# A change to a kernel

A Trainium2 kernel in Tile. Each change is traced through the code before it is run; then its result is given, and at the end why.

## The inputs

From the reference program:

~~~python
kernel_name = 'mk_prb_d1_jaxref_r4_4aa810'
~~~

The reference program's inputs, by name, type and shape:

~~~text
L0_attn_hidden_states: float32 [4, 1024, 512]
L0_attn_Wq: float32 [512, 2048]
L0_attn_bq: float32 [2048]
L0_attn_Wcmp: float32 [512, 1]
L0_attn_bcmp: float32 [1]
L0_attn_Wk: float32 [512, 128]
L0_attn_bk: float32 [128]
L0_attn_Wv: float32 [512, 128]
L0_attn_bv: float32 [128]
L0_attn_Wlk: float32 [512, 2048]
L0_attn_blk: float32 [2048]
L0_attn_Wlv: float32 [512, 2048]
L0_attn_blv: float32 [2048]
L0_attn_qn_w: float32 [128]
L0_attn_kn_w: float32 [128]
L0_attn_Wo: float32 [2048, 512]
L0_attn_bo: float32 [512]
L0_ffn_input2: float32 [512, 512]
L0_ffn_scale: float32 []
L0_ffn_scale1: float32 []
~~~

## The kernel

This version passes the check below. Lines that stand in the diff are not repeated here, as marked.

~~~python
import math
from contextlib import ExitStack
import numpy as np
import concourse.bass as bass
import concourse.tile as tile
from concourse import mybir
from concourse.bass import ds, ts
from concourse.masks import make_identity
from concourse._compat import with_exitstack
F32 = mybir.dt.float32
BF16 = mybir.dt.bfloat16
U32 = mybir.dt.uint32
AF = mybir.ActivationFunctionType
ALU = mybir.AluOpType
AX = mybir.AxisListType
P = 128
D = 128
RATIO = 4
ROPE = 64
HALF = ROPE // 2
BLK = 32
NB = P // BLK
EPS_LN = 1e-5
EPS_RMS = 1e-6
NEG = -1e30
TAKEN = 3e38
TAKEN_FROM = 1e38
FP8_MIN_NORMAL = 2.0**-6
FP8_OVERFLOW = 1.1 * 2.0**119
@with_exitstack
def kernel_body(
    ctx: ExitStack,
    tc: tile.TileContext,
    hidden: bass.AP,
    Wq: bass.AP,
    bq: bass.AP,
    Wcmp: bass.AP,
    bcmp: bass.AP,
    Wk: bass.AP,
    bk: bass.AP,
    Wv: bass.AP,
    bv: bass.AP,
    Wlk: bass.AP,
    blk: bass.AP,
    Wlv: bass.AP,
    blv: bass.AP,
    qn_w: bass.AP,
    kn_w: bass.AP,
    Wo: bass.AP,
    bo: bass.AP,
    input2: bass.AP,
    scale: bass.AP,
    scale1: bass.AP,
    rope: bass.AP,
    rows: bass.AP,
    out: bass.AP,
):
    nc = tc.nc
    B, S, HID = hidden.shape
    NH = Wq.shape[1] // D
    KK = HID // P
    NCH = S // P
    NU = NH // 2
    NE = P // RATIO
    NT = B * NCH
    assert S // RATIO <= 2 * P and NU == 8 and HID == 512
    const = ctx.enter_context(tc.tile_pool(name="const", bufs=1))
    work = ctx.enter_context(tc.tile_pool(name="work", bufs=2))
    dram = ctx.enter_context(tc.tile_pool(name="dram", bufs=2, space=bass.MemoryType.DRAM))
    psum = ctx.enter_context(tc.tile_pool(name="psum", bufs=2, space=bass.MemoryType.PSUM))
# ... lines 71 to 79 stand in the diff
        xt = work.tile([P, HID], F32, tag="x", name=f"x_{t}", bufs=3)
        nc.sync.dma_start(xt, hidden[b, ts(c, P), :])
        x_tiles[t] = xt
    def load_angles(t):
        c = t % NCH
        cs = work.tile([P, ROPE], F32, tag="cs", name=f"cs_{t}")
        nc.sync.dma_start(cs, rope[ts(c, P), :])
        cse = work.tile([NE, ROPE], F32, tag="cse", name=f"cse_{t}")
        nc.sync.dma_start(
# ... lines 89 to 200 stand in the diff
            m.bitcast(U32), v.bitcast(U32), 0x7F800000, None, ALU.bitwise_and
# ... lines 202 to 241 stand in the diff
        nc.gpsimd.tensor_scalar(r, ss, mul, eps, ALU.mult, ALU.add)
        nc.gpsimd.tensor_tensor(r, r, nhalf[: ss.shape[0], 0:n], ALU.pow)
        return r
    def square_sum(acc, src, name):
        junk = work.tile([P, D], BF16, tag="junk", name=f"junk_{name}", bufs=1)
        nc.scalar.activation(junk[: src.shape[0]], src, AF.Square, accum_out=acc)
    def rotate(th, cs, nh, a, name):
        p = th.shape[0]
        a = a.rearrange("p (h t f) -> p h t f", h=nh, t=2)
        bb = work.tile([P, 4, 2, HALF], F32, tag="ropeb", name=f"rb_{name}", bufs=1)
        bb = bb[:p, 0:nh]
        x12 = th[:, :, 0:ROPE].rearrange("p h (t f) -> p h t f", t=2)
        def wide(v):
            return v.unsqueeze(1).unsqueeze(1).to_broadcast([p, nh, 2, HALF])
        nc.gpsimd.tensor_tensor(bb, x12, wide(cs[:, HALF:ROPE]), ALU.mult)
        nc.vector.tensor_tensor(a, x12, wide(cs[:, 0:HALF]), ALU.mult)
        nc.vector.tensor_tensor(x12[:, :, 0, :], a[:, :, 0, :], bb[:, :, 1, :], ALU.subtract)
        nc.vector.tensor_tensor(x12[:, :, 1, :], a[:, :, 1, :], bb[:, :, 0, :], ALU.add)
    entries = {}
    chunks = {}
    def chunk_prep(t):
        b, c = divmod(t, NCH)
        xt = x_tiles[t]
        if c == 0:
            entries[b] = (
# ... lines 267 to 290 stand in the diff
                lp[0:1, 0:P],
                wcmp_sb[:, k : k + 1],
                xnT[:, k, :],
# ... lines 294 to 302 stand in the diff
        def over_r(v):
# ... lines 304 to 318 stand in the diff
        )
        entT = work.tile([P, KK, NE], F32, tag="entT", name=f"entT_{t}", bufs=1)
        nc.vector.tensor_reduce(
            entT.rearrange("p k n -> p (k n)"),
            prod.rearrange("p k (n r) -> p (k n) r", r=RATIO),
# ... lines 324 to 343 stand in the diff
        square_sum(ess, ep[0:NE, 0:D], f"e{t}")
# ... lines 345 to 384 stand in the diff
        w = units[n]
        for i in heads:
            square_sum(w["ss"][:, i : i + 1], w["qp"][:, ts(i, D)], f"{n}_{i}")
    def spread(n):
        w = units[n]
        w["r"] = rstd_of(w["ss"], 4, 1.0 / D, EPS_RMS, f"r_{n}")
    def normalize(n):
        t, u = place(n)
        w = units[n]
        qp, r = w.pop("qp"), w["r"]
        th = work.tile([P, 4, D], F32, tag="th", name=f"th_{n}", bufs=1)
        for i in range(4):
            nc.vector.scalar_tensor_tensor(
                th[:, i, :],
                qp[:, ts(i, D)],
                r[:, i : i + 1],
                norm_w[:, i // 2, :],
                ALU.mult,
                ALU.mult,
            )
        thb = work.tile([P, NB, 2, 2 * BLK], F32, tag="thb", name=f"thb_{n}", bufs=1)
        spare = thb.rearrange("p b t x -> p (b t x)")[:, 0 : 4 * ROPE]
        rotate(th, angles[t][0], 4, spare, f"{n}")
        w["th"], w["thb"] = th, thb
    def turn_keys(n):
        w = units[n]
        th = w.pop("th").rearrange("p g (b i) -> p b g i", i=BLK)
        thb = w.pop("thb")
        nc.vector.transpose(
            thb[:, :, 0, :].rearrange("p b (i g) -> p b g i", g=2), th[:, :, 0:2, :]
        )
        nc.vector.transpose(
            thb[:, :, 1, :].rearrange("p b (g i) -> p b g i", g=2), th[:, :, 2:4, :]
        )
        turned = dram.tile([NB, NB, BLK, 4 * BLK], F32, tag="qk", name=f"qk_{n}")
        for a in range(NB):
            nc.sync.dma_start(
                turned[a].rearrange("b j x -> j b x"),
                thb[ds(a * BLK, BLK)].rearrange("p b t x -> p b (t x)"),
            )
        w["turned"] = turned
    def fetch_keys(n):
        w = units[n]
        turned = w.pop("turned").rearrange("a b j (t x) -> t (b j) a x", t=2)
        qT = work.tile([P, NB, 2 * BLK], F32, tag="qT", name=f"qT_{n}")
        lkT = work.tile([P, NB, 2 * BLK], F32, tag="lkT", name=f"lkT_{n}", bufs=NU + 2)
        nc.sync.dma_start(qT, turned[0])
        nc.sync.dma_start(lkT, turned[1])
        w["qT"], w["lkT"] = qT.rearrange("p a (i g) -> p (a i) g", g=2), lkT
    def values_of(n):
        t, u = place(n)
        xnT = chunks[t]
        vp = pp(f"vp_{n}")
        for k in range(KK):
            nc.tensor.matmul(
                vp[:, 0:256],
                xnT[:, k, :],
                wlv_sb[u][:, k, :],
                start=(k == 0),
                stop=(k == KK - 1),
            )
        units[n]["vp"] = vp
    def keep_values(n):
        w = units[n]
        lv = work.tile([P, 2, D], F32, tag="lv", name=f"lv_{n}", bufs=NU + 2)
        nc.scalar.copy(lv.rearrange("p h d -> p (h d)"), w.pop("vp")[:, 0:256])
        w["lv"] = lv
    heads = {}
    probs = [work.tile([P, 512], F32, name=f"prob_{h}", bufs=1) for h in range(2)]
    def columns(n):
        t, _ = place(n)
        c = t % NCH
        lo = 0 if c else P
        m = (c + 1) * NE
        return c, m, ds(lo, 2 * P - lo), ds(2 * P, m)
    def scores(n, h):
        t, _ = place(n)
        c, m, loc, spa = columns(n)
        w = units[n]
        qT, lkT = w["qT"], w["lkT"]
        ckT, _ = entries[t // NCH]
        sc = psum.tile([P, 512], F32, tag="sc", name=f"sc_{n}_{h}")
        q = qT[:, :, h]
        nc.tensor.matmul(sc[:, loc], ident_b, mask_b[:, loc], start=True, stop=False)
        if c:
            nc.tensor.matmul(
                blocks(sc[:, 0:P]),
                q,
                units[n - NU]["lkT"][:, :, ds(h * BLK, BLK)],
                start=False,
                stop=False,
            )
        nc.tensor.matmul(
            blocks(sc[:, P : 2 * P]), q, lkT[:, :, ds(h * BLK, BLK)], start=False, stop=True
        )
        nc.tensor.matmul(sc[:, spa], q, ckT[:, 0:m], start=True, stop=False)
        nc.tensor.matmul(
            sc[:, ds(2 * P + m - NE, NE)],
            ident_b,
            mask_b[:, 2 * P : 2 * P + NE],
            start=False,
            stop=True,
        )
        heads[n, h] = {"sc": sc}
    def weigh(n, h):
        c, m, loc, spa = columns(n)
        w = heads[n, h]
        sc = w.pop("sc")
        top = work.tile([P, 8], F32, tag="top", name=f"top_{n}_{h}")
        neg = work.tile([P, 2], F32, tag="neg", name=f"neg_{n}_{h}")
        tot = work.tile([P, 2], F32, tag="tot", name=f"tot_{n}_{h}", bufs=3)
        taken = work.tile([P, 2 * P], BF16, tag="taken", name=f"taken_{n}_{h}")
        prob = probs[h]
        if n % (NU * NCH) == 0:
            nc.gpsimd.memset(prob[:, 2 * P + NE : 4 * P], 0.0)
        nc.vector.reduce_max(neg[:, 0:1], sc[:, loc], AX.X, negate=True)
        nc.vector.max(top, sc[:, spa])
        nc.vector.tensor_scalar(neg[:, 1:2], top[:, 0:1], -1.0, 1e29, ALU.mult, ALU.min)
        nc.vector.match_replace(taken[:, 0:m], top, sc[:, spa], TAKEN)
        nc.scalar.activation(
            prob[:, loc], sc[:, loc], AF.Exp, bias=neg[:, 0:1], accum_out=tot[:, 0:1]
        )
        nc.scalar.activation(prob[:, spa], sc[:, spa], AF.Exp, bias=neg[:, 1:2])
        w.update(tot=tot, taken=taken, prob=prob)
    def settle(n, h):
        c, m, loc, spa = columns(n)
        w = heads[n, h]
        tot, taken, prob = w["tot"], w["taken"], w["prob"]
        nc.vector.scalar_tensor_tensor(
            prob[:, spa],
            taken[:, 0:m],
            TAKEN_FROM,
            prob[:, spa],
            ALU.is_ge,
            ALU.mult,
            accum_out=tot[:, 1:2],
# ... lines 521 to 528 stand in the diff
    def of_heads(tile_, n):
        g = 2 * len(parts_of(n))
        return tile_[:, 0 : NB * g * BLK].rearrange("p (b g i) -> p b g i", g=g, i=BLK)
    def turn(n):
        parts = parts_of(n)
        g = len(parts)
        pb = work.tile([P, 1024], F32, tag="probB", name=f"probB_{n}", bufs=1)
        pb = of_heads(pb, n)
        for h in range(2):
            prob = heads.pop((n, h))["prob"]
            nc.vector.transpose(
                pb[:, :, ds(h * g, g), :],
                prob[:, parts[0] * P : (parts[-1] + 1) * P].rearrange(
                    "p (g b i) -> p b g i", b=NB, i=BLK
                ),
            )
        turned = dram.tile([P, 1024], F32, tag="pr", name=f"pr_{n}")
        turned = turned[:, 0 : NB * 2 * g * BLK]
        nc.sync.dma_start(turned, pb.rearrange("p b g i -> p (b g i)"))
        units[n]["pr"] = turned
    def fetch(n):
        probT = work.tile([P, 1024], F32, tag="probT", name=f"probT_{n}", bufs=1)
        probT = of_heads(probT, n)
        turned = units[n].pop("pr").rearrange("(a j) (b x) -> b j a x", a=NB, b=NB)
        for b in range(NB):
            nc.sync.dma_start(
                probT[ds(b * BLK, BLK)].rearrange("j a g i -> j a (g i)"), turned[b]
            )
        units[n]["probT"] = probT
    def values(n):
        t, _ = place(n)
        _, cv = entries[t // NCH]
        w, parts = units[n], parts_of(n)
        cp = psum.tile([P, 2, P], F32, tag="ctx", name=f"cp_{n}", bufs=1)
        probT = w.pop("probT")
        for h in range(2):
            for i in parts:
                if i < 2:
                    v = (w if i else units[n - NU])["lv"][:, h, :]
                else:
                    v = cv[:, i - 2, :]
                nc.tensor.matmul(
                    blocks(cp[:, h, :]),
                    v,
                    probT[:, :, h * len(parts) + i - parts[0], :],
                    start=(i == parts[0]),
                    stop=(i == parts[-1]),
# ... lines 576 to 584 stand in the diff
        t, u = place(n)
# ... lines 586 to 643 stand in the diff
    "L0_attn_Wlv", "L0_attn_blv", "L0_attn_qn_w", "L0_attn_kn_w", "L0_attn_Wo", "L0_attn_bo",
    "L0_ffn_input2", "L0_ffn_scale", "L0_ffn_scale1",
]
_OUTS = [((4, 1024, 512), "float32")]
def _constants(seq):
    freq = np.float32(1.0) / np.float32(10000.0) ** (
        np.arange(HALF, dtype=np.float32) * np.float32(2.0 / ROPE)
    )
    ang = np.arange(seq, dtype=np.float32)[:, None] * freq[None, :]
    rope = np.concatenate([np.cos(ang), np.sin(ang)], axis=1).astype(np.float32)
    r = np.arange(P) % 32
    rows = [(r // 3 == s) for s in range(3)] + [(r % 3 == k) for k in range(3)]
    return {"rope": rope, "rows": np.stack(rows, axis=1).astype(np.float32)}
def kernel(**inputs):
    import concourse.bacc as _bacc
    from concourse.bass_utils import run_bass_kernel_spmd as _run
    nc = _bacc.Bacc("TRN2", target_bir_lowering=False, num_devices=1)
    given = {name: np.ascontiguousarray(inputs[name]).reshape(np.shape(inputs[name]) or (1,)) for name in _INS}
    given.update(_constants(given[_INS[0]].shape[1]))
    arrays, args = {}, []
    for name, a in given.items():
        arrays[f"in_{name}_dram"] = a
        args.append(
            nc.dram_tensor(
                f"in_{name}_dram", a.shape, mybir.dt.from_np(a.dtype), kind="ExternalInput"
            ).ap()
        )
    for i, (shape, dtype) in enumerate(_OUTS):
        dt = mybir.dt.from_np(np.dtype(dtype))
        args.append(nc.dram_tensor(f"out_{i}_dram", shape, dt, kind="ExternalOutput").ap())
    with tile.TileContext(nc) as tc:
        kernel_body(tc, *args)
    r = _run(nc, [arrays], core_ids=[0])
    return r.results[0]["out_0_dram"]
~~~

## The check

Each version is built for the chip and then run in the instruction-level simulator with its race detector on. The run must end, and the outputs must be finite and agree with the reference within bounds. A version can fail by a data race, a semaphore race, a deadlock, NaN or inf, wrong values, a read of memory that it has not written, or a refusal by the build. The simulator fills memory that was never written with NaN and refuses most reads of bytes that still belong to an earlier tile. Tile gives a tile its slot at its first write; tiles of one tag take their slots in the order in which the code first writes them, while other ready work may be reordered; a deadlock over slots is found when the kernel is built.

## Change 1, to the kernel above

~~~diff
--- before.py
+++ after.py
@@ -71,9 +71,10 @@
     def blocks(v):
         return v.rearrange("p (b i) -> p b i", i=BLK)
     def scratch(name, shape=(P, 512), dtype=F32):
-        return work.tile(list(shape), dtype, tag="scratch", name=name)
+        return work.tile(list(shape), dtype, tag="scratch", name=name, bufs=3)
     def pp(name):
         return psum.tile([P, 512], F32, tag="pp", name=name, bufs=2)
+    ctx.enter_context(tc.manual_schedule())
     x_tiles, angles = {}, {}
     def load_x(t):
         b, c = divmod(t, NCH)
@@ -89,112 +90,109 @@
             cse, rope.rearrange("(n r) f -> n r f", r=RATIO)[ts(c, NE), RATIO - 1, :]
         )
         angles[t] = (cs, cse)
+    wqk_sb = [const.tile([P, KK, 512], F32, name=f"wqk_{u}") for u in range(NU)]
+    wlv_sb = [const.tile([P, KK, 256], F32, name=f"wlv_{u}") for u in range(NU)]
+    wo_sb = [const.tile([P, 2, HID], F32, name=f"wo_{u}") for u in range(NU)]
+    def load_wqk(u, engine):
+        for i, w in enumerate((Wq, Wlk)):
+            engine.dma_start(
+                wqk_sb[u][:, :, ts(i, 256)], w[:, ts(u, 256)].rearrange("(k p) n -> p k n", p=P)
+            )
+    def load_wlv(u, engine):
+        engine.dma_start(wlv_sb[u], Wlv[:, ts(u, 256)].rearrange("(k p) n -> p k n", p=P))
+    def load_wo(u, engine):
+        engine.dma_start(wo_sb[u], Wo[ts(u, 256), :].rearrange("(h p) n -> p h n", p=P))
     load_x(0)
+    load_wqk(0, nc.sync)
     load_angles(0)
-    wcmp_sb = const.tile([P, KK], F32, name="wcmp_sb")
-    with nc.allow_non_contiguous_dma(reason="512 words once"):
-        nc.sync.dma_start(wcmp_sb, Wcmp.rearrange("(k p) o -> p (k o)", p=P))
-    bcmp_sb = const.tile([1, 1], F32, name="bcmp_sb")
-    nc.sync.dma_start(bcmp_sb, bcmp.partition_broadcast(1))
-    scales = const.tile([P, 2], F32, name="scales")
-    nc.sync.dma_start(scales[:, 0:1], scale.partition_broadcast(P))
-    nc.sync.dma_start(scales[:, 1:2], scale1.partition_broadcast(P))
-    rows_sb = const.tile([P, 6], F32, name="rows_sb")
-    nc.sync.dma_start(rows_sb, rows)
+    load_wlv(0, nc.sync)
     wkv_sb = const.tile([P, KK, 2 * D], F32, name="wkv_sb")
     nc.sync.dma_start(wkv_sb[:, :, 0:D], Wk.rearrange("(k p) n -> p k n", p=P))
     nc.sync.dma_start(wkv_sb[:, :, D : 2 * D], Wv.rearrange("(k p) n -> p k n", p=P))
+    load_wqk(1, nc.sync)
+    load_x(1)
+    load_angles(1)
+    load_wlv(1, nc.sync)
+    load_wqk(2, nc.sync)
+    load_wlv(2, nc.sync)
+    bias_f = work.tile([P, 1024], F32, tag="probT", name="bias_f", bufs=1)[0:BLK, 0:512]
+    nc.vector.memset(bias_f, 0.0)
+    wcmp_sb = const.tile([P, KK], F32, name="wcmp_sb")
+    with nc.allow_non_contiguous_dma(reason="512 words once"):
+        nc.scalar.dma_start(wcmp_sb, Wcmp.rearrange("(k p) o -> p (k o)", p=P))
+    nc.scalar.dma_start(bias_f[0:NU, 0:256], bq.rearrange("(u n) -> u n", u=NU))
+    nc.scalar.dma_start(bias_f[0:NU, 256:512], blk.rearrange("(u n) -> u n", u=NU))
+    nc.scalar.dma_start(bias_f[NU : NU + 1, 0:D], bk.partition_broadcast(1))
+    nc.scalar.dma_start(bias_f[NU : NU + 1, D : 2 * D], bv.partition_broadcast(1))
     norm_w = const.tile([P, 2, D], F32, name="norm_w")
-    nc.sync.dma_start(norm_w[:, 0, :], qn_w.partition_broadcast(P))
-    nc.sync.dma_start(norm_w[:, 1, :], kn_w.partition_broadcast(P))
-    bias_f = work.tile([P, 1024], F32, tag="probT", name="bias_f", bufs=1)[:, 0:512]
-    nc.vector.memset(bias_f, 0.0)
-    for u in range(NU):
-        s, j = divmod(u, 4)
-        at = ds(32 * j + 3 * s, 3)
-        nc.gpsimd.dma_start(bias_f[at, 0:256], bq[ts(u, 256)].partition_broadcast(3))
-        nc.gpsimd.dma_start(bias_f[at, 256:512], blk[ts(u, 256)].partition_broadcast(3))
-    nc.gpsimd.dma_start(bias_f[6:9, 0:D], bk.partition_broadcast(3))
-    nc.gpsimd.dma_start(bias_f[6:9, D : 2 * D], bv.partition_broadcast(3))
-    wqk_sb, wlv_sb, wo_sb = [], [], []
-    for u in range(NU):
-        wqk = const.tile([P, KK, 512], F32, name=f"wqk_{u}")
-        nc.sync.dma_start(
-            wqk[:, :, 0:256], Wq[:, ts(u, 256)].rearrange("(k p) n -> p k n", p=P)
-        )
-        nc.sync.dma_start(
-            wqk[:, :, 256:512], Wlk[:, ts(u, 256)].rearrange("(k p) n -> p k n", p=P)
-        )
-        wlv = const.tile([P, KK, 256], F32, name=f"wlv_{u}")
-        nc.sync.dma_start(wlv, Wlv[:, ts(u, 256)].rearrange("(k p) n -> p k n", p=P))
-        wqk_sb.append(wqk)
-        wlv_sb.append(wlv)
-        if u == 0:
-            load_x(1)
-            load_angles(1)
-    for u in range(NU):
-        wo = const.tile([P, 2, HID], F32, name=f"wo_{u}")
-        nc.sync.dma_start(wo, Wo[ts(u, 256), :].rearrange("(h p) n -> p h n", p=P))
-        wo_sb.append(wo)
+    nc.scalar.dma_start(norm_w[:, 0, :], qn_w.partition_broadcast(P))
+    nc.scalar.dma_start(norm_w[:, 1, :], kn_w.partition_broadcast(P))
+    bcmp_sb = const.tile([1, 1], F32, name="bcmp_sb")
+    nc.scalar.dma_start(bcmp_sb, bcmp.partition_broadcast(1))
+    scales = const.tile([P, 2], F32, name="scales")
+    nc.scalar.dma_start(scales[:, 0:1], scale.partition_broadcast(P))
+    nc.scalar.dma_start(scales[:, 1:2], scale1.partition_broadcast(P))
+    nhalf = const.tile([P, 4], F32, name="nhalf")
+    nc.vector.memset(nhalf, -0.5)
+    ones = const.tile([1, P], F32, name="ones")
+    nc.vector.memset(ones, 1.0)
     ident = const.tile([P, P], F32, name="ident")
     make_identity(nc, ident)
     ident_b = const.tile([P, P], BF16, name="ident_b")
-    nc.vector.tensor_copy(ident_b, ident)
-    ones = const.tile([1, P], F32, name="ones")
-    nc.vector.memset(ones, 1.0)
-    nhalf = const.tile([P, 4], F32, name="nhalf")
-    nc.vector.memset(nhalf, -0.5)
-    mask_f = scratch("mask_f")
-    nc.gpsimd.memset(mask_f[:, 0 : 2 * P + NE], 0.0)
-    for cols, step, base, mult in (
-        (ds(0, P), 1, 0, -1),
-        (ds(P, P), -1, 0, 1),
-        (ds(2 * P, NE), -RATIO, 1 - RATIO, 1),
-    ):
-        n = NE if step == -RATIO else P
-        nc.gpsimd.affine_select(
-            out=mask_f[:, cols],
-            in_=mask_f[:, cols],
-            compare_op=ALU.is_ge,
-            fill=NEG,
-            base=base,
-            pattern=[[step, n]],
-            channel_multiplier=mult,
-        )
+    inv = const.tile([P, 1], F32, name="inv")
+    bias_b = const.tile([P, 512], BF16, name="bias_b")
+    nc.vector.memset(bias_b, 0.0)
+    sel = const.tile([P, NU + 1], BF16, name="sel")
     mask_b = const.tile([P, 2 * P + NE], BF16, name="mask_b")
-    nc.vector.tensor_copy(mask_b, mask_f[:, 0 : 2 * P + NE])
-    sel = const.tile([P, NU + 1, P], BF16, name="sel")
-    nc.vector.memset(sel, 0.0)
-    for u in range(NU + 1):
-        s, j = divmod(u, 4)
-        at = ds(32 * j, 32)
-        nc.vector.tensor_copy(
-            sel[at, u, :], rows_sb[at, s : s + 1].to_broadcast([32, P])
-        )
-    nc.vector.tensor_scalar(
-        norm_w[:, 0, :], norm_w[:, 0, :], 1.0 / math.sqrt(D), None, ALU.mult
-    )
-    inv = const.tile([P, 2], F32, name="inv")
-    nc.vector.reciprocal(inv, scales)
-    def split_rows(dst, src, np_, tag):
-        part = scratch(f"part_{tag}", (P, 512), BF16)
-        acc = work.tile([P, 1024], F32, tag="probB", name=f"acc_{tag}", bufs=1)[:, 0:512]
-        for k in range(3):
-            nc.vector.tensor_copy(part[:np_], src[:np_])
-            if k < 2:
-                nc.vector.tensor_tensor(src[:np_], src[:np_], part[:np_], ALU.subtract)
-            pick = rows_sb[:np_, 3 + k : 4 + k]
-            if k == 0:
-                nc.vector.tensor_scalar(acc[:np_], part[:np_], pick, None, ALU.mult)
-            else:
-                nc.vector.scalar_tensor_tensor(
-                    acc[:np_], part[:np_], pick, acc[:np_], ALU.mult, ALU.add
-                )
-        nc.vector.tensor_copy(dst, acc[:np_])
-    bias_b = const.tile([P, 512], BF16, name="bias_b")
-    split_rows(bias_b, bias_f, P, "in")
+    bo_sb = const.tile([P, HID], F32, name="bo_sb")
+    blvT = const.tile([P, NH], F32, name="blvT")
+    def small_constants():
+        nc.vector.tensor_copy(ident_b, ident)
+        nc.vector.tensor_scalar(
+            norm_w[:, 0, :], norm_w[:, 0, :], 1.0 / math.sqrt(D), None, ALU.mult
+        )
+        part = work.tile([P, 1024], F32, tag="probB", name="part", bufs=1).bitcast(BF16)
+        part = part[0:BLK, 0:512]
+        nc.vector.tensor_copy(bias_b[0:BLK, :], bias_f)
+        nc.vector.tensor_tensor(bias_f, bias_f, bias_b[0:BLK, :], ALU.subtract)
+        nc.vector.tensor_copy(part, bias_f)
+        nc.vector.tensor_copy(bias_b[BLK : 2 * BLK, :], part)
+        nc.vector.tensor_tensor(bias_f, bias_f, part, ALU.subtract)
+        nc.vector.tensor_copy(bias_b[2 * BLK : 3 * BLK, :], bias_f)
+        nc.vector.tensor_tensor(
+            sel, ident[:, 0 : NU + 1], ident[:, BLK : BLK + NU + 1], ALU.add
+        )
+        nc.vector.tensor_tensor(
+            sel, sel, ident[:, 2 * BLK : 2 * BLK + NU + 1], ALU.add
+        )
+    def masks():
+        mask_f = scratch("mask_f")
+        nc.gpsimd.memset(mask_f[:, 0 : 2 * P + NE], 0.0)
+        for cols, step, base, mult in (
+            (ds(0, P), 1, 0, -1),
+            (ds(P, P), -1, 0, 1),
+            (ds(2 * P, NE), -RATIO, 1 - RATIO, 1),
+        ):
+            n = NE if step == -RATIO else P
+            nc.gpsimd.affine_select(
+                out=mask_f[:, cols],
+                in_=mask_f[:, cols],
+                compare_op=ALU.is_ge,
+                fill=NEG,
+                base=base,
+                pattern=[[step, n]],
+                channel_multiplier=mult,
+            )
+        nc.vector.tensor_copy(mask_b, mask_f[:, 0 : 2 * P + NE])
+    def late_constants():
+        nc.gpsimd.dma_start(bo_sb, bo.partition_broadcast(P))
+        with nc.allow_non_contiguous_dma(reason="2048 words once"):
+            nc.gpsimd.dma_start(blvT, blv.rearrange("(h d) -> d h", d=D))
+        nc.vector.tensor_scalar(blvT, blvT, 0.5, None, ALU.mult)
+        nc.vector.tensor_tensor(inv, scales[:, 0:1], scales[:, 1:2], ALU.mult)
+        nc.vector.reciprocal(inv, inv)
     def quantize(dst, src, scalar, tag):
-        v = scratch(f"qv_{tag}")
+        v = scratch(f"qv_{tag}") if tag[0] == "x" else src
         m = scratch(f"qm_{tag}")
         nc.vector.tensor_scalar(v, src, scalar, None, ALU.mult)
         nc.vector.tensor_scalar(
@@ -202,40 +200,19 @@
         )
         nc.vector.tensor_scalar(m, m, FP8_MIN_NORMAL, 1.5 * 2.0**20, ALU.max, ALU.mult)
         nc.gpsimd.tensor_tensor(v, v, m, ALU.add)
+        yield
         nc.gpsimd.tensor_tensor(v, v, m, ALU.subtract)
+        yield
         nc.gpsimd.tensor_scalar(m, v, FP8_OVERFLOW, 0.0, ALU.mult, ALU.mult)
+        yield
         nc.gpsimd.tensor_tensor(dst, v, m, ALU.add)
+        yield
     w2_sb = const.tile([P, KK, HID], BF16, name="w2_sb")
     def load_w2():
         for k in range(KK):
             w2f = scratch(f"w2f_{k}")
             nc.gpsimd.dma_start(w2f, input2[ts(k, P), :])
-            quantize(w2_sb[:, k, :], w2f, scales[:, 1:2], f"w2_{k}")
-            yield
-    bias_o = const.tile([P, HID], BF16, name="bias_o")
-    nc.vector.memset(bias_o, 0.0)
-    def out_bias():
-        blvT = const.tile([P, NH], F32, name="blvT")
-        blv_n = scratch("blv_n", (NH, D))
-        nc.gpsimd.dma_start(blv_n, blv.rearrange("(h d) -> h d", d=D))
-        bt = pp("blvT_ps")
-        nc.tensor.transpose(bt[:, 0:NH], blv_n, ident[:NH, :NH])
-        nc.scalar.mul(blvT, bt[:, 0:NH], 0.5)
-        bo3 = scratch("bo3", (3, HID))
-        nc.gpsimd.dma_start(bo3, bo.partition_broadcast(3))
-        yield
-        ps = pp("bias_o_ps")
-        for h in range(NH):
-            nc.tensor.matmul(
-                ps[0:3, :],
-                blvT[:, h : h + 1].to_broadcast([P, 3]),
-                wo_sb[h // 2][:, h % 2, :],
-                start=(h == 0),
-                stop=(h == NH - 1),
-            )
-        nc.vector.tensor_tensor(bo3, bo3, ps[0:3, :], ALU.add)
-        split_rows(bias_o[0:3, :], bo3, 3, "out")
-        yield
+            yield from quantize(w2_sb[:, k, :], w2f, scales[:, 1:2], f"w2_{k}")
     def rstd_of(ss, n, mul, eps, name):
         r = work.tile([P, 4], F32, tag="rstd", name=name, bufs=4)
         r = r[: ss.shape[0], 0:n]
@@ -267,24 +244,26 @@
                 work.tile([P, 2 * P], F32, tag="ckT", name=f"ckT_{b}"),
                 work.tile([P, 2, D], F32, tag="cv", name=f"cv_{b}"),
             )
-            nc.gpsimd.memset(entries[b][1], 0.0)
         ckT, cv = entries[b]
         st = work.tile([P, 8], F32, tag="lnst", name=f"lnst_{t}")
         nc.vector.bn_stats(st[:, 0:6], xt)
         nc.vector.bn_aggr(st[:, 6:8], st[:, 0:6])
         r = rstd_of(st[:, 7:8], 1, 1.0, EPS_LN, f"lnr_{t}")
-        yield
+        yield "A0"
+        if c == 0:
+            nc.gpsimd.memset(cv, 0.0)
+        yield "B0"
         xn = scratch(f"xn_{t}")
         nc.vector.tensor_scalar(xn, xt, st[:, 6:7], r, ALU.subtract, ALU.mult)
-        yield
+        yield "A1"
         xp = pp(f"xp_{t}")
         for k in range(KK):
             nc.tensor.transpose(xp[:, ts(k, P)], xn[:, ts(k, P)], ident)
-        yield
+        yield "B1"
         xnT = work.tile([P, KK, P], F32, tag="xnT", name=f"xnT_{t}")
         nc.scalar.copy(xnT.rearrange("p k s -> p (k s)"), xp)
         chunks[t] = xnT
-        yield
+        yield "A2"
         lp = pp(f"lp_{t}")
         for k in range(KK):
             nc.tensor.matmul(
@@ -294,9 +273,9 @@
                 start=(k == 0),
                 stop=(k == KK - 1),
             )
-        yield
-        wl = work.tile([1, NE, RATIO], F32, tag="wl", name=f"wl_{t}", bufs=1)
-        wlf = wl.rearrange("p n r -> p (n r)")
+        yield "B2"
+        wlf = work.tile([P, P], F32, tag="few", name=f"wl_{t}", bufs=1)[0:1, :]
+        wl = wlf.rearrange("p (n r) -> p n r", r=RATIO)
         red = work.tile([1, 2, NE], F32, tag="red", name=f"red_{t}", bufs=1)
         nc.vector.tensor_scalar(wlf, lp[0:1, 0:P], bcmp_sb[0:1, 0:1], None, ALU.add)
         nc.vector.tensor_reduce(red[:, 0, :], wl, AX.X, ALU.max)
@@ -304,15 +283,15 @@
             return v.unsqueeze(2).to_broadcast([1, NE, RATIO])
         nc.vector.tensor_tensor(wl, wl, over_r(red[:, 0, :]), ALU.subtract)
         nc.scalar.activation(wlf, wlf, AF.Exp)
-        yield
+        yield "A3"
+        yield "B3"
         nc.vector.tensor_reduce(red[:, 1, :], wl, AX.X, ALU.add)
         nc.vector.reciprocal(red[:, 1, :], red[:, 1, :])
         nc.vector.tensor_tensor(wl, wl, over_r(red[:, 1, :]), ALU.mult)
-        yield
-        yield
+        yield "A4"
         wp = pp(f"wp_{t}")
         nc.tensor.matmul(wp[:, 0:P], ones, wlf, start=True, stop=True)
-        yield
+        yield "B4"
         prod = scratch(f"prod_{t}", (P, KK, P))
         nc.vector.tensor_tensor(
             prod, xnT, wp[:, 0:P].unsqueeze(1).to_broadcast([P, KK, P]), ALU.mult
@@ -324,20 +303,24 @@
             AX.X,
             ALU.add,
         )
-        yield
+        yield "A5"
         ep = pp(f"ep_{t}")
-        nc.tensor.matmul(
-            ep[0:NE, 0 : 2 * D], sel[:, NU, 0:NE], bias_b[:, 0 : 2 * D], start=True, stop=False
-        )
         for k in range(KK):
             nc.tensor.matmul(
                 ep[0:NE, 0 : 2 * D],
                 entT[:, k, :],
                 wkv_sb[:, k, :],
-                start=False,
-                stop=(k == KK - 1),
-            )
-        yield
+                start=(k == 0),
+                stop=False,
+            )
+        nc.tensor.matmul(
+            ep[0:NE, 0 : 2 * D],
+            sel[:, NU : NU + 1].to_broadcast([P, NE]),
+            bias_b[:, 0 : 2 * D],
+            start=False,
+            stop=True,
+        )
+        yield "B5"
         g, o = divmod(c * NE, P)
         nc.scalar.copy(cv[o : o + NE, g, :], ep[0:NE, D : 2 * D])
         ess = work.tile([NE, 1], F32, tag="ess", name=f"ess_{t}", bufs=1)
@@ -345,40 +328,46 @@
         er = rstd_of(ess, 1, 1.0 / D, EPS_RMS, f"er_{t}")
         ck = work.tile([NE, 1, D], F32, tag="ck", name=f"ck_{t}", bufs=1)
         nc.scalar.copy(ck[:, 0, :], ep[0:NE, 0:D])
-        yield
+        yield "A6"
+        yield "B6"
         nc.vector.scalar_tensor_tensor(
             ck[:, 0, :], ck[:, 0, :], er, norm_w[0:NE, 1, :], ALU.mult, ALU.mult
         )
-        ra = scratch(f"ra_e{t}", (NE, ROPE))
+        ra = work.tile([P, P], F32, tag="few", name=f"ra_e{t}", bufs=1)[0:NE, 0:ROPE]
         rotate(ck, angles[t][1], 1, ra, f"e{t}")
-        x8 = work.tile([P, KK * P], BF16, tag="x8", name=f"x8_{t}", bufs=1)
-        quantize(x8, xnT.rearrange("p k s -> p (k s)"), scales[:, 0:1], f"x_{t}")
-        yield
-        yield
+        yield "A7"
         cp = pp(f"cp_{t}")
         nc.tensor.transpose(cp[:, 0:NE], ck[:, 0, :], ident[:NE, :NE])
+        yield "B7"
+        nc.vector.tensor_copy(ckT[:, ts(c, NE)], cp[:, 0:NE])
+        yield "A8"
+    def chunk_eight(t):
+        xt, xnT = x_tiles[t], chunks[t]
+        x8 = work.tile([P, KK * P], BF16, tag="x8", name=f"x8_{t}", bufs=1)
+        src = xnT.rearrange("p k s -> p (k s)")
+        yield from quantize(x8, src, scales[:, 0:1], f"x_{t}")
+        yield
         fp = pp(f"fp_{t}")
         for k in range(KK):
             nc.tensor.matmul(
                 fp, x8[:, ts(k, P)], w2_sb[:, k, :], start=(k == 0), stop=(k == KK - 1)
             )
-        nc.vector.tensor_copy(ckT[:, ts(c, NE)], cp[:, 0:NE])
+        yield
         f = scratch(f"f_{t}")
-        nc.vector.tensor_scalar(f, fp, inv[:, 0:1], inv[:, 1:2], ALU.mult, ALU.mult)
+        nc.vector.scalar_tensor_tensor(f, fp, inv, bo_sb, ALU.mult, ALU.add)
         nc.gpsimd.tensor_tensor(xt, xt, f, ALU.add)
-        yield
     units = {}
     def place(n):
         return divmod(n, NU)
     def queries(n):
         t, u = place(n)
         xnT = chunks[t]
-        qp = psum.tile([P, 512], F32, tag="qp", name=f"qp_{n}", bufs=1)
-        nc.tensor.matmul(qp, sel[:, u, :], bias_b, start=True, stop=False)
+        qp = psum.tile([P, 512], F32, tag="qp", name=f"qp_{n}")
         for k in range(KK):
-            nc.tensor.matmul(
-                qp, xnT[:, k, :], wqk_sb[u][:, k, :], start=False, stop=(k == KK - 1)
-            )
+            nc.tensor.matmul(qp, xnT[:, k, :], wqk_sb[u][:, k, :], start=(k == 0), stop=False)
+        nc.tensor.matmul(
+            qp, sel[:, u : u + 1].to_broadcast([P, P]), bias_b, start=False, stop=True
+        )
         ss = work.tile([P, 4], F32, tag="ss", name=f"ss_{n}")
         units[n] = {"qp": qp, "ss": ss}
     def squares(n, heads):
@@ -521,8 +510,11 @@
         )
         nc.vector.tensor_scalar(tot, tot, 1e-9, None, ALU.max)
         nc.vector.reciprocal(tot, tot)
+        nc.vector.tensor_scalar(prob[:, spa], prob[:, spa], tot[:, 1:2], None, ALU.mult)
+    def settle_window(n, h):
+        _, _, loc, _ = columns(n)
+        prob, tot = heads[n, h]["prob"], heads[n, h]["tot"]
         nc.scalar.mul(prob[:, loc], prob[:, loc], tot[:, 0:1])
-        nc.vector.tensor_scalar(prob[:, spa], prob[:, spa], tot[:, 1:2], None, ALU.mult)
     def parts_of(n):
         c, m, _, _ = columns(n)
         return range(0 if c else 1, 3 if m <= P else 4)
@@ -576,9 +568,18 @@
                 )
         w["cp"] = cp
     def keep_context(n):
+        _, u = place(n)
         w = units[n]
-        cT = work.tile([P, 2, P], F32, tag="cT", name=f"cT_{n}")
-        nc.scalar.mul(cT, w.pop("cp"), 0.5)
+        cT = work.tile([P, 2, P], F32, tag="cT", name=f"cT_{n}", bufs=1)
+        cp = w.pop("cp")
+        for h in range(2):
+            nc.scalar.activation(
+                cT[:, h, :],
+                cp[:, h, :],
+                AF.Identity,
+                bias=blvT[:, 2 * u + h : 2 * u + h + 1],
+                scale=0.5,
+            )
         w["cT"] = cT
     outs = {}
     def to_output(n):
@@ -586,58 +587,88 @@
         b, c = divmod(t, NCH)
         if u == 0:
             outs[t] = psum.tile([P, HID], F32, tag="out", name=f"op_{t}", bufs=1)
-            nc.tensor.matmul(outs[t], sel[:, 0, :], bias_o, start=True, stop=False)
         op, cT = outs[t], units[n].pop("cT")
         for h in range(2):
             nc.tensor.matmul(
-                op, cT[:, h, :], wo_sb[u][:, h, :], start=False, stop=(u == NU - 1 and h == 1)
+                op,
+                cT[:, h, :],
+                wo_sb[u][:, h, :],
+                start=(u == 0 and h == 0),
+                stop=(u == NU - 1 and h == 1),
             )
         if u == NU - 1:
             xt = x_tiles[t]
             nc.vector.tensor_tensor(xt, xt, op, ALU.add)
             nc.sync.dma_start(out[b, ts(c, P), :], xt)
     NN = NT * NU
-    for _ in load_w2():
-        pass
-    for _ in chunk_prep(0):
-        pass
-    setup = out_bias()
-    prep = iter(())
-    def for_unit(n, *steps):
+    running = []
+    def steps(n=1):
+        for g in running:
+            for _ in range(n):
+                next(g, None)
+    def until(g, step):
+        for at in g:
+            if at == step:
+                break
+    def for_unit(n, *todo):
         if 0 <= n < NN:
-            for f, *more in steps:
+            for f, *more in todo:
                 f(n, *more)
-    with tc.manual_schedule():
-        for s in range(-3, NN + 2):
-            t, u = place(s)
-            if u == 5 and t + 2 < NT:
-                prep = chunk_prep(t + 2)
-            if u == 3 and 0 <= t and t + 2 < NT:
-                load_x(t + 2)
-            for_unit(s, (scores, 0), (scores, 1))
-            for_unit(s - 2, (keep_context,))
-            for_unit(s, (weigh, 0), (weigh, 1))
-            for_unit(s + 2, (queries,))
-            for_unit(s, (settle, 0))
-            for_unit(s + 2, (squares, (0, 1)))
-            for_unit(s, (settle, 1))
-            for_unit(s + 2, (squares, (2, 3)), (spread,))
-            for_unit(s, (turn,))
-            if s == 0:
-                for _ in setup:
-                    pass
-            for_unit(s - 2, (to_output,))
-            next(prep, None)
-            for_unit(s - 1, (values,))
-            for_unit(s + 1, (values_of,))
-            for_unit(s + 2, (normalize,), (turn_keys,))
-            for_unit(s, (fetch,))
-            for_unit(s + 1, (keep_values,))
-            for_unit(s + 2, (fetch_keys,))
-            next(prep, None)
-            if u == 6 and 0 <= t and t + 2 < NT:
-                load_angles(t + 2)
-            units.pop(s - 1 - NU, None)
+    first, eight_weights = chunk_prep(0), load_w2()
+    until(first, "A2")
+    small_constants()
+    until(first, "B2")
+    masks()
+    for s in range(-2, NN + 2):
+        t, u = place(s)
+        if s == -1:
+            running = [chunk_prep(1)]
+        if u == 5 and 0 <= t and t + 2 < NT:
+            running = [*running[-2:], chunk_prep(t + 2)]
+        if u == 2 and 0 <= t < NT:
+            running = [*running[-2:], chunk_eight(t)]
+        if u == 3 and 0 <= t and t + 2 < NT:
+            load_x(t + 2)
+        for_unit(s, (scores, 0), (scores, 1))
+        for_unit(s - 2, (keep_context,))
+        for_unit(s, (weigh, 0), (weigh, 1))
+        for_unit(s + 2, (queries,))
+        for_unit(s, (settle, 0), (settle, 1))
+        if s == -2:
+            until(first, "A4")
+        steps()
+        for_unit(s + 2, (squares, (0, 1, 2, 3)), (spread,))
+        for_unit(s, (settle_window, 0), (settle_window, 1))
+        for_unit(s - 2, (to_output,))
+        if s == -2:
+            until(first, "A5")
+        if s == -1:
+            until(first, "A7")
+        steps()
+        for_unit(s, (turn,))
+        for_unit(s + 1, (values_of,))
+        for_unit(s + 2, (normalize,))
+        for_unit(s - 1, (values,))
+        for_unit(s, (fetch,))
+        for_unit(s + 2, (turn_keys,), (fetch_keys,))
+        for_unit(s + 1, (keep_values,))
+        if s == -1:
+            until(first, "A8")
+        if s < NU:
+            if s < 2:
+                for _ in range(4):
+                    next(eight_weights, None)
+            if s == -1:
+                late_constants()
+            if 3 <= s + 5 < NU:
+                load_wqk(s + 5, nc.gpsimd)
+            if 3 <= s + 4 < NU:
+                load_wlv(s + 4, nc.gpsimd)
+            if 0 <= s + 1 < NU:
+                load_wo(s + 1, nc.gpsimd)
+        if u == 6 and 0 <= t and t + 2 < NT:
+            load_angles(t + 2)
+        units.pop(s - 1 - NU, None)
 _INS = [
     "L0_attn_hidden_states", "L0_attn_Wq", "L0_attn_bq", "L0_attn_Wcmp", "L0_attn_bcmp",
     "L0_attn_Wk", "L0_attn_bk", "L0_attn_Wv", "L0_attn_bv", "L0_attn_Wlk", "L0_attn_blk",
~~~

### Trace

1. The diff, hunk by hunk.
   - `scratch` goes from 2 to 3 slots, and `tc.manual_schedule()` now covers the whole body. `pp` keeps `bufs=2`.
   - Weight tiles are made first; their loads move to sync, scalar and gpsimd queues. `bias_f` becomes 32 rows, `sel` [128, 9], `bias_b` three 32-row blocks. `bo_sb` and `blvT` replace `bias_o`.
   - `quantize` gains four yields and works in place for `w2`.
   - `chunk_prep` has labelled yields A0..A8; tag `few` holds `wl` and `ra_e`; the bias matmul moves last.
   - `chunk_eight` is a separate generator that writes `fp` in tag `pp`.
   - `qp` has 2 slots. `settle` is split. `cT` has 1 slot and takes its bias through an activation.
   - `to_output` starts its own group, and the main loop is rebuilt around `running`, `steps` and `until`.

2. Space. SBUF changes in bytes: scratch +2048, `bo_sb` +2048, `bias_o` -1024, `sel` 2304 to 18, `rows_sb` -24, `cT` -1024, `inv` -4, `wl` 512 replaced by `few` 512. The net is -266, or -256 with 32-byte rounding. The total is about 212174 of 212992 (the SBUF page's ≈208 KiB), below that of the passing version. PSUM: sc 2, pp 2, qp 2, ctx 1, out 1 = 8 banks of 8. It fits exactly.

3. Bias numbers. Row u of `bias_f` holds bq and blk of unit u, and row 8 holds bk and bv. The leading part goes to `bias_b` rows 0..31, the first remainder to 32..63, the second to 64..95. `sel` sums identity columns u, 32+u and 64+u, so column u picks exactly those three rows. The other rows of both are zero. Input pairs of each VectorE op start at partition 0, so the quadrant hazard of the Trainium skill's VectorE page does not arise. `bias_f` is memset whole over its 32 rows before the DMAs land.

4. Output numbers. The context gets `scale=0.5` and bias `blvT` times 0.5, column `2 * u + h`, matching the old product. `inv` is 1/(s0*s1), [P,1]. `late_constants` runs at s=-1; `inv` and `bo_sb` are first read in `f` at s=5, and `blvT` in `keep_context(0)` at s=2. Written before read.

5. Weights. `load_wqk(s + 5, ...)` brings 3 at s=-2, read by `queries(3)` at s=1. `load_wlv(3)` comes at s=-1, read at s=2. `load_wo(0)` comes at s=-1, read at s=2. `load_w2` makes four nexts per trip for s=-2..1, one k per trip, so `w2_sb` is complete before `fp_0`. All closed.

6. Generator timing. `chunk_prep` yields in order A0, B0, A1, B1, ..., A7, B7, A8. With two `steps()` per trip, call 2k+1 gives A_k in the first `steps()` and call 2k+2 gives B_k in the second. `chunk_prep(1)` starts at s=-1, so k = s+1. `chunk_prep(2)` starts at s=5, so k = s-5. It ends at s=13, still within `running[-2:]`. Nothing unfinished is dropped.

7. Does `xnT_2` overwrite `xnT_0` too early? It is written at s=7 in the first `steps()`; the last reader of `xnT_0` is `values_of(7)` at s=6. Closed. `x_3` is loaded at s=11, and `x_0` leaves in `to_output(7)` at s=9. `cs_2` is loaded at s=6, after `normalize(7)` at s=5.

8. Scratch, three slots. `qv` and `qm` of `chunk_eight(0)` live from s=2 to s=3 (calls 1 to 4); `prod_1` comes at s=4 and `f_0` at s=5. At s=10 `prod_2` is finished within its call before `eight1` begins. Never more than three are live. `few`: `wl_1` lives s=1..3 and `ra_e1` comes at s=6. Closed.

9. Tag `pp`, two slots. Users are `xp`, `lp`, `wp`, `ep`, `cp`, `fp` and `vp`. In prep, a PSUM tile is written on the way to a B label (second `steps()`) and read on the way to the next A label (first `steps()` of the next trip). `vp` is written after the second `steps()` by `for_unit(s + 1, (values_of,))` and read in `keep_values` at the end of the trip. A lone prep therefore has two live: its own and `vp`. That just fits.

10. Is `fp` live at the same time? `chunk_eight(0)` starts at s=2. Calls 1..4 stop at the four yields of `quantize`, call 5 stops at the bare `yield` after `yield from`, and call 6 runs the `fp` matmuls. Calls 5 and 6 fall at s=4, so `fp_0` is written in the second `steps()` of s=4 and read by `scalar_tensor_tensor(f, fp, inv, bo_sb, ...)` in the first `steps()` of s=5.

11. Prep 1 at s=4 has k=5: call 12 runs `ep = pp(f"ep_{t}")` and its matmuls and yields "B5". Its readers, `nc.scalar.copy(cv[...], ep...)`, `square_sum` and the `ck` copy, come at s=5 in the first `steps()`. So after the second `steps()` of s=4 both `ep_1` and `fp_0` are held. Then `values_of(5)` opens `vp_5`, a third `pp` tile for two slots.

12. Could the release still come, with the queues running apart? TensorE order under the manual schedule: `ep_1`, `fp_0`, `vp_5`, ..., `scores(5)` at s=5. `vp_5` needs `ep_1` or `fp_0` released.
    - The `ep_1` readers on ScalarE stand behind `weigh(5)`'s `nc.scalar.activation(prob[:, loc], sc[:, loc], AF.Exp, ...)`.
    - The `fp_0` reader on VectorE stands behind `nc.vector.reduce_max(neg[:, 0:1], sc[:, loc], ...)` of unit 5.
    - Both need `sc_5`, which `scores(5)` writes on TensorE after `vp_5`.

    The Trainium skill's PSUM page calls the ScalarE and VectorE queues strict FIFO and says matmuls start and complete in program order, so neither side can pass. That is a closed cycle for either choice of slot.

13. Is it only a start-up accident? At s=12 prep 2 has k=7, so call 16 writes `cp_2`; `eight1`, started at s=10, writes `fp_1` in call 6; then `values_of(13)` opens `vp_13`. The same three are live. It recurs in steady state. Nothing before s=4 has it: at s=-1 `first` stands at "A7" with no `pp` tile held across `vp_0`, and its `cp_0` is written and read after `keep_values(0)`.

14. Other single-slot tags. `cT` is written in `keep_context(s-2)` and read in `to_output(s-2)` of the same trip. `ctx` is written by `values(s-1)` and read by `keep_context` in the next trip, before the next `values`. `qp` is read in `normalize` of its own trip. None blocks.

15. Weighing. Arithmetic, space and initialisation hold as traced. The certain fault is the third live `pp` tile at s=4: `vp_5` waits for readers queued behind work that waits on `scores(5)`, itself queued behind `vp_5`. With the order fixed by `manual_schedule`, no reordering escapes it, and the build should report the slot deadlock before any value is computed.

Verdict before the run: it deadlocks (chance of passing: 5 in 100).

### Result

The version deadlocked.

~~~text
DeadlockException: Deadlock detected!
Tile vp_5_932 (needed by I-933, InstMatmult from kernel.py::428) is waiting for a slot of tag 'pp' of pool 'psum' (bufs=2); all of that tag's slots are held by ep_1_916, fp_0_922.
Tile probT_4_953 (needed by I-954, InstDMACopy from kernel.py::546) is waiting for a slot of tag 'probT' of pool 'work' (bufs=1); all of that tag's slots are held by probT_3_829.
If the tiles on a line above must be live at the same time, raise bufs= for their tag or give some of them another tag.
  line 705, in kernel: with tile.TileContext(nc) as tc:
~~~

## Trying a fix

Steps 9 to 12 found this fault. The message's `vp_5_932` waits on tag `pp` (bufs=2), held by `ep_1_916` and `fp_0_922`; `probT_4_953` waits behind it, because `values(3)`, reader of `probT_3_829`, follows `vp_5` on TensorE. `fp` must be released before `values_of`.

~~~diff
--- before.py
+++ after.py
@@ -347,4 +347,5 @@
         src = xnT.rearrange("p k s -> p (k s)")
         yield from quantize(x8, src, scales[:, 0:1], f"x_{t}")
+        yield
         yield
         fp = pp(f"fp_{t}")
~~~

Call 7 writes `fp_0` in the first `steps()` of s=5, after prep 1 has read `ep_1`; call 8 reads it in the second, before `vp_6`. At s=13 prep 2 reads `cp_2` before `fp_1` opens. Tag `pp` then never needs three slots. No space is added, and `xt` is updated before `to_output(7)` at s=9. `f_0` finds scratch free. The remaining risk is a fault after s=4 that the deadlock hid. Chance of passing: 87 in 100.

The patched version deadlocked.

~~~text
DeadlockException: Deadlock detected!
Tile vp_7_1182 (needed by I-1183, InstMatmult from kernel.py::429) is waiting for a slot of tag 'pp' of pool 'psum' (bufs=2); all of that tag's slots are held by cp_1_1170, xp_2_1172.
Tile probT_6_1203 (needed by I-1204, InstDMACopy from kernel.py::547) is waiting for a slot of tag 'probT' of pool 'work' (bufs=1); all of that tag's slots are held by probT_5_1079.
If the tiles on a line above must be live at the same time, raise bufs= for their tag or give some of them another tag.
  line 706, in kernel: with tile.TileContext(nc) as tc:
~~~

### A second try, on top of the first

The first fault is gone: `ep_1` and `fp_0` no longer hold `pp`, and another fault that it hid shows. `vp_7_1182` finds both slots held by `cp_1_1170` and `xp_2_1172`; `probT_6_1203` waits behind it, since `values(5)` must read `probT_5_1079`. `chunk_prep(1)` starts at s=-1, so its call 16 writes `cp_1` in the second `steps()` of s=6. `if u == 5` starts `chunk_prep(2)` at s=5, so its call 4 writes `xp_2` in the same `steps()`; then `values_of(7)` wants a third slot. Step 9 counted one prep at a time. The repair tried here parts the two. Starting at u == 7 gives every prep the eight-trip spacing that the start at s=-1 sets, and leaves the start-up untouched.

~~~diff
--- before.py
+++ after.py
@@ -625,5 +625,5 @@
         if s == -1:
             running = [chunk_prep(1)]
-        if u == 5 and 0 <= t and t + 2 < NT:
+        if u == 7 and 0 <= t and t + 2 < NT:
             running = [*running[-2:], chunk_prep(t + 2)]
         if u == 2 and 0 <= t < NT:
~~~

Prep 2 starts at s=7, where prep 1 makes call 17 and reads `cp_1`; `xp_2` comes at s=8. At s=13 prep 2 reads `ep_2` before `fp_1` opens, and `fp_1` is read before `vp_14`, so two slots suffice in every trip. The later start still gives `xnT_2` at s=9 for `queries(16)` at s=14, and `ckT` columns at s=15 for `scores(16)`. Scratch stays within three. The risk is a later fault of another tag or in the values. Chance of passing: 87 in 100.

The patched version passed the check.

The run confirms that both edits together build and give right values in the simulator; it was not run on a chip. The patch cures the fault, at the price of the overlap of neighbouring preps and of an earlier start. Run 1 refuted "Tag `pp` then never needs three slots": s=6 still did. "gives every prep the eight-trip spacing" leaves out prep 0, begun before the loop. The `u == 7` line was not run alone.

## Why change 1 failed

With each engine's order fixed by `tc.manual_schedule()`, a tile that finds its tag's slots full waits until the last use of a held tile has run. That use may stand later in the code, on another engine, if neither it nor anything before it in its queue needs the waiting instruction or one queued behind it. Here, if the readers of all held tiles stand behind work that needs a matmul behind the waiting one, the order is a cycle. This follows from the in-order queues and the slot count, and the messages bear it out.

The second fault obeys the same rule between two instances of one generator. `chunk_prep` needs 17 calls, two per trip, so it reaches into a ninth trip; starts six trips apart, at s=-1 and s=5, let both hold a tile when `values_of` runs. The readers again follow `weigh` of the next unit. Starts eight trips apart meet only where the older instance makes its last read.

The kernel before the change read `cp` and `fp` in the generator step that wrote them. It also kept one `prep` at a time, begun at `u == 5` from s=-3 on, eight trips apart.

On a chip. The build stops while the instructions are being ordered, so no program exists and nothing reaches a chip.

The trace in hindsight. The forecast was right. Step 11 decided it, with step 12 closing the cycle.

The trace missed a second fault that the first one hid. Step 6 gives both schedules, k = s+1 for prep 1 and k = s-5 for prep 2, but does not lay them side by side at s=6, and step 9 counts only "a lone prep".

Step 8 is false in "`wl_1` lives s=1..3": it is first written in call 7, at s=2, and last read by the `wp` matmul in call 10, at s=3. The conclusion on `few` stands.

Step 2 gives "about 212174 of 212992" without the sum; its net of -266 recounts correctly.

Step 14 omits `probT`, which waits only as a consequence. It also lists `qp` under single-slot tags, though the change gives `qp` two slots, as steps 1 and 2 say; that it does not block stands.

Step 1 is loose on the queues: `wqk_sb`, `wlv_sb` and `wo_sb` load from sync and gpsimd only, and the scalar queue takes `wcmp_sb`, most of the biases, `norm_w` and `scales`. Nothing in the verdict rests on it.

The recurrence in step 13 recounts correctly for s=12 but was never reached. In the patched version `fp_1` is written and read at s=13 and `cp_2` is written at s=14. The change as given stopped in the build before any value was computed; its arithmetic is borne out only by the pass of the patched version.

To carry over. When a change moves the last use of a pooled tile away from its first write, or moves the start of a generator, under `tc.manual_schedule()`, count the live tiles of each tag at every point where another generator, another instance of the same generator or a unit opens one. Where the count exceeds the slots, check whether the uses that would free a slot need, or are queued behind work that needs, the waiting instruction or one queued behind it.
